# A change to a kernel

A Trainium2 kernel in raw Bass. Each change is traced through the code before it is run; then its result is given, and at the end why.

## The inputs

From the reference program:

~~~python
kernel_name = 'mk_perceiver_d2_seqx_r8_75a08e'
~~~

The reference program's inputs, by name, type and shape:

~~~text
x: float32 [8, 32, 256]
ctx_2048: float32 [8, 512, 256]
mask_BxS2_bk0: bool [8, 512]
L0_xattn_ln_w: float32 [256]
L0_xattn_ln_b: float32 [256]
L0_xattn_wq: float32 [2048, 256]
L0_xattn_wq_scale: float32 []
L0_xattn_q_in_scale: float32 [256]
L0_xattn_wqx: float32 [2048, 256]
L0_xattn_wqx_scale: float32 []
L0_xattn_qx_in_scale: float32 [256]
L0_xattn_wk: float32 [1024, 256]
L0_xattn_wk_scale: float32 []
L0_xattn_k_in_scale: float32 [256]
L0_xattn_wv: float32 [1024, 256]
L0_xattn_wv_scale: float32 []
L0_xattn_v_in_scale: float32 [256]
L0_xattn_w_kv_x: float32 [2048, 256]
L0_xattn_qln_w: float32 [128]
L0_xattn_qln_b: float32 [128]
L0_xattn_kln_w: float32 [128]
L0_xattn_kln_b: float32 [128]
L0_xattn_qxln_w: float32 [128]
L0_xattn_qxln_b: float32 [128]
L0_xattn_kxln_w: float32 [128]
L0_xattn_kxln_b: float32 [128]
L0_xattn_wproj: float32 [256, 4096]
L0_xattn_proj_w_scale: float32 []
L0_xattn_proj_in_scale: float32 []
L0_xattn_proj_smooth: float32 [4096]
L0_attn_Wxproj: float32 [129, 256]
L0_attn_Winproj: float32 [64, 256]
L0_attn_Woutproj: float32 [256, 64]
L0_attn_conv_w: float32 [256, 1, 4]
L0_attn_conv_b: float32 [256]
L0_attn_A_log: float32 [64]
L0_attn_D: float32 [256]
L0_ffn_Wr: float32 [256, 8]
L0_ffn_Wg: float32 [8, 256, 256]
L0_ffn_Wu: float32 [8, 256, 256]
L0_ffn_Wd: float32 [8, 256, 256]
L1_attn_Wq: float32 [256, 256]
L1_attn_Wk: float32 [256, 64]
L1_attn_Wv: float32 [256, 64]
L1_attn_Wo: float32 [256, 256]
L1_ffn_lut: float32 [16]
L1_ffn_gate_idx: int32 [688, 256]
L1_ffn_up_idx: int32 [688, 256]
L1_ffn_down_idx: int32 [256, 688]
~~~

## The kernel

This version passes the check below. Parts that the changes do not touch are left out, as marked.

~~~python
from contextlib import ExitStack
import concourse.bass as bass
from concourse import mybir
fp32 = mybir.dt.float32
fp32r = mybir.dt.float32r
bf16 = mybir.dt.bfloat16
u16 = mybir.dt.uint16
u8 = mybir.dt.uint8
i32 = mybir.dt.int32
ALU = mybir.AluOpType
ACT = mybir.ActivationFunctionType
AX = mybir.AxisListType.X
DS = bass.DynSlice
B, S, C, NK = 8, 32, 256, 512
T = B * S
TT, CT, KT = T // 128, C // 128, NK // 128
G, HPG, D = 8, 2, 128
NH = G * HPG
# ... lines 19 to 22 left out
SSM = 64
NE = 8
INTER, IPAD = 688, 768
IT = IPAD // 128
LUTN = 16
# ... lines 28 to 97 left out
def build(nc, io, out):
    ctx = ExitStack()
    with ctx:
# ... lines 101 to 103 left out
        def tensor(name, dtype):
            with ExitStack() as stack:
                if at[name]:
                    stack.enter_context(nc.sbuf_tensor(f"below_{name}_{dtype}", [128, at[name]], fp32))
                return stack.enter_context(nc.sbuf_tensor(f"{name}_{dtype}", [128, size[name]], dtype))
# ... lines 109 to 113 left out
        def sem(name):
            return ctx.enter_context(nc.semaphore(name))
# ... lines 116 to 128 left out
        def bank(n, *dims):
            v = PS[:, n * 512:(n + 1) * 512]
            if len(dims) == 2:
                return v[:, 0:dims[0] * dims[1]].rearrange("p (a b) -> p a b", a=dims[0])
            if len(dims) == 3:
                return v[:, 0:dims[0] * dims[1] * dims[2]].rearrange("p (a b c) -> p a b c", a=dims[0], b=dims[1])
            return v
# ... lines 136 to 149 left out
        st, mv = small(NH, 6), small(NH, 2)
        var, rs0, rs, nt = small(32), small(32), small(32), small(32)
# ... lines 152 to 169 left out
        h, hT = buf("h", TT, C), buf("hT", CT, T)
# ... lines 171 to 175 left out
        ln_var, ln_rstd, ln_done = sem("ln_var"), sem("ln_rstd"), sem("ln_done")
# ... lines 177 to 224 left out
        def stats(dve, step, n, srcs, k):
            for i, src in enumerate(srcs):
                last = nc.vector.bn_stats(st[:, i, :], src)
            step(last)
            for i in range(n):
                last = nc.vector.bn_aggr(mv[:, i, :], st[:, i, :])
            last.then_inc(ln_var, 1)
            dve.wait_ge(ln_rstd, k + 1)
        def act_rstd(act, step, n, k, src=None, scale=1.0):
# ... lines 234 to 293 left out
        def keep_clock(n, nb):
            for _ in range(n):
                nc.tensor.matmul(bank(nb), busy[:, 0:128], busy, start=True, stop=True)
        def loop_pe(pe, turn, mix_core, scores_core):
            def step(b, k, pair=None, prev=True, more=True, late_pair=None, scored=False):
                if not scored:
                    scores(b, k)
                if prev:
                    mix(b - 1, 1 - k, 0)
                maxima(b)
                if prev and more:
                    mix(b - 1, 1 - k, 1)
                    total(b - 1)
                    spread(b)
                elif prev:
                    mix(b - 1, 1 - k, 1, range(2))
                    spread(b)
                    mix(b - 1, 1 - k, 1, range(2, KT))
                    total(b - 1)
                else:
                    spread(b)
                if pair is not None:
                    values(pair, 0)
                    values(pair, 1)
                if late_pair is not None:
                    keys(b + 1, 1 - k, range(2))
                    values(late_pair, 0)
                    values(late_pair, 1)
                    keys(b + 1, 1 - k, range(2, KT))
                elif more:
                    keys(b + 1, 1 - k)
            def scores(b, k, tiles=range(KT)):
# ... lines 326 to 329 left out
                for t in tiles:
# ... lines 331 to 341 left out
                    lo = A_lo[:, b, :, :] if isinstance(b, int) else A_lo[:, DS(b, 1), :, :].rearrange(
                        "p o c m -> p (o c) m")
                    product(score_bank(b, t), k, t, A_hi, lo).then_inc(st_full, 1)
            def keys(b, k, tiles=range(KT)):
# ... lines 346 to 398 left out
            def project_core(parts):
                pe.wait_ge(ring_read["act"], reads("act", RING_AT["mix4"] + 4))
                o = bank(6, TT, C)
                for part in parts:
                    pe.wait_ge(wpc_split, part + 1)
                    pe.wait_ge(catc_ready, part + 1)
                    for i in range(4 * part, 4 * part + 4):
                        for j in range(TT):
                            cat = catc[:, i, j * 128:j * 128 + 128]
                            nc.tensor.matmul(o[:, j, :], cat, wpc_hi[:, i, :], start=i == 0 and j == 0, stop=False,
                                             skip_group_check=True)
                            last = nc.tensor.matmul(o[:, j, :], cat, wpc_lo[:, i, :], start=False, stop=i == NH - 1,
                                                    skip_group_check=True)
# ... lines 412 to 474 left out
            pe.wait_ge(sq_ready, 8 * B)
# ... lines 476 to 489 left out
        def split_A(act, b):
            if b:
                act.wait_ge(st_full, 4 * b)
            nc.scalar.activation(A_hi, A[:, b, :, :], ACT.Copy).then_inc(A_hi_ready, 1)
        def loop_act(act, self_step, read_queries, core_exponentials, smooth):
            def split_context(b, k):
                act.wait_ge(ld_ctxT[k], 8 * (b - k) + 16)
                nc.scalar.activation(ctx_hi[k], ctxT[k], ACT.Copy).then_inc(ctx_hi_ready, 1)
# ... lines 498 to 516 left out
            def step(b, k, prev=True, more=True, next_context=True):
                if b == 0:
                    squares(1, 1, 0)
                if more:
                    split_A(act, b + 1)
                if b:
                    for m in range(3):
                        leaf(act, b - 1, m)
                if prev and more:
                    inverse(b - 1)
                if next_context:
                    split_context(b + 2, k)
                if more:
                    for t in range(1 if b == 0 else 0, KT):
                        squares(b + 1, 1 - k, t)
                    key_rstd(b + 1, 1 - k)
                exponentials(b, k)
                if prev and not more:
                    inverse(b - 1)
# ... lines 536 to 568 left out
            nc.scalar.activation(nt[:, 31:32], nt[:, 0:1], ACT.Copy).then_inc(loop_over, 1)
        LUT_STEPS = 6
        def leaf(act, k, m):
            if k == 0:
                act.wait_ge(bits_ready, m + 1)
            elif k == 1:
                act.wait_ge(lut_term, m + 1)
            else:
                act.wait_ge(lut_added[m], 16 * (k - 1))
            nc.scalar.activation(lutt[:, m, :], low_bit[:, m, :], ACT.Identity, scale=lut_gap[:, k:k + 1],
                                 bias=col("lut", 2 * k)).then_inc(lut_leaf, 1)
        def term(dve, k, m):
            dve.wait_ge(lut_leaf, 3 * k + m + 1)
            nc.vector.scalar_tensor_tensor(lutt[:, m, :] if k else lutw[:, m, :], idx[:, m, :], float(2 * k),
                                           lutt[:, m, :], ALU.is_equal, ALU.mult).then_inc(lut_term, 1)
# ... lines 584 to 587 left out
        def loop_pool(pool, self_step):
            pool.wait_ge(proj_full, 6)
            for m in range(3):
                pool.dma_start(idx[:, m, :], io["idx"][:, m, :]).then_inc(ld_idx[m], 16)
# ... lines 592 to 598 left out
            nc.gpsimd.memset(nt[:, 30:31], 0.0).then_inc(loop_over, 1)
        def lo_of_A(dve, b):
            dve.wait_ge(A_hi_ready, b + 1)
            nc.vector.tensor_tensor(A_lo[:, b, :, :], A[:, b, :, :], A_hi, ALU.subtract).then_inc(A_split, 1)
        def lo_of_context(dve, b, k):
            dve.wait_ge(ctx_hi_ready, b + 1)
            nc.vector.tensor_tensor(ctx_lo[k], ctxT[k], ctx_hi[k], ALU.subtract).then_inc(ctx_split, 1)
# ... lines 606 to 612 left out
        def loop_dve(dve, self_step, quantize_core):
# ... lines 614 to 629 left out
            def split_weights():
                for i in range(4):
                    dve.wait_ge(wpx_hi_ready, i + 1)
                    nc.vector.tensor_tensor(wpx_lo[:, 4 * i:4 * i + 4, :], wpx[:, 4 * i:4 * i + 4, :],
                                            wpx_hi[:, 4 * i:4 * i + 4, :], ALU.subtract).then_inc(wpx_split, 1)
            def step(b, k, pair=None, next_context=True, late_pair=None):
                score_tiles(b, k)
                if b == 1:
                    add_core()
                    low_bits(dve, self_step, 2)
                    even_part(2)
                    lo_of_context(dve, 2, 0)
                    dve.wait_ge(bits_ready, 3)
                if b > 1:
                    lo_of_A(dve, b + 1)
                sums(b - 1, 1 - k)
                maxima(b)
                if b == 1:
                    lo_of_A(dve, 2)
                term(dve, b - 1, 0)
                shift(b, k)
                normalise(b - 1, 1 - k)
                if pair is not None:
                    read_values(pair, 0)
                    quantize_values(pair, 0)
                if next_context:
                    lo_of_context(dve, b + 2, k)
                if b == 4:
                    split_weights()
                term(dve, b - 1, 1)
                if pair is not None:
                    read_values(pair, 1)
                    quantize_values(pair, 1)
                term(dve, b - 1, 2)
                if late_pair is not None:
                    for hf in range(2):
                        read_values(late_pair, hf)
                        quantize_values(late_pair, hf)
                key_scale(b + 1, 1 - k)
            def low_of_core_weights(i):
                dve.wait_ge(wpc_hi_ready, i + 1)
                nc.vector.tensor_tensor(wpc_lo[:, 4 * i:4 * i + 4, :], wpc[:, 4 * i:4 * i + 4, :],
                                        wpc_hi[:, 4 * i:4 * i + 4, :], ALU.subtract).then_inc(wpc_split, 1)
# ... lines 673 to 712 left out
            def maxima(b):
# ... lines 714 to 716 left out
                nc.vector.tensor_tensor(mshift, mbeta, offset[:, b, :], ALU.subtract).then_inc(m_ready, 1)
# ... lines 718 to 753 left out
            nc.vector.memset(nt[:, 29:30], 0.0).then_inc(v_read, 1)
# ... lines 755 to 769 left out
            def quantize_heads(b, nb, heads):
# ... lines 771 to 780 left out
                nc.vector.tensor_tensor(catx[:, heads, b * S:(b + 1) * S], y.rearrange("p (a q) -> p a q", a=n),
                                        m.rearrange("p (a q) -> p a q", a=n), ALU.subtract).then_inc(catx_ready, 1)
# ... lines 783 to 800 left out
            nc.vector.memset(nt[:, 29:30], 0.0).then_inc(loop_over, 1)
        keysT_all, keys_all = buf("keysT", CT, B, NK), buf("keys", B, KT, C)
        o_ = [0]
        def ssm(*dims):
# ... lines 805 to 810 left out
        w_ssm, w_ssmo = buf("ssmw", CT, 4 * SSM), buf("ssmw", C, skip=4 * CT * SSM)[0:SSM, :]
        hpad, xc = buf("hpad", CT, B, S + 3), ssm(CT, T)
        diagD, diag_tap = buf("mask", CT, 128), buf("mask", 4, 128, skip=CT * 128)
        sx, sy, sz, su, sa = (ssm(T)[0:SSM, :] for _ in range(5))
        wr = buf("ssmw", CT, NE, skip=4 * CT * SSM + C)
        assert o_[0] <= 2 * 2 * CT * T, o_
        wgu = [buf(name, 2, CT * C, skip=2 * k * CT * C) for name in ("gu_a", "gu_b") for k in range(2)]
        wdn = buf("down", NE, CT * C)
        wgu_lo = [buf(name, 2, CT * C, skip=2 * k * CT * C, dtype=fp32r) for name in ("gu_a", "gu_b") for k in range(2)]
        wgu_hi = [buf("gu_hi", 2, CT * C, skip=2 * k * CT * C, dtype=fp32r) for k in range(2)]
        hT_hi, hT_lo = buf("hT_hi", CT, T, dtype=fp32r), buf("hT_lo", CT, T, dtype=fp32r)
        hT_hi_ready, hT_split, gu_hi_ready, gu_split = (sem(n) for n in (
# ... lines 823 to 832 left out
        def rot(*dims):
# ... lines 834 to 847 left out
        sgf, hm = buf("ffn", IT, T), buf("ffn", IT, T, skip=IT * T)
        ld_w = {n: sem("ld_" + n) for n in ("ssm", "keysT", "keys", "mask", "rot")}
        ld_e, ld_down = [sem(f"ld_experts{n}") for n in range(4)], sem("ld_down")
        first_ready, x_ready, turned, hT_ready, taps_ready, hpad_zero, padded, conv_full, conv_copied = (sem(n) for n in (
            "first_ready", "x_ready", "turned", "hT_ready", "taps_ready", "hpad_zero", "padded", "conv_full", "conv_copied"))
        ssm_p, conv_ready, ssm_x, soft_in, soft_out, decay, hm_ready, ssm_out_full = (sem(n) for n in (
            "ssm_p", "conv_ready", "ssm_x", "soft_in", "soft_out", "decay", "hm_ready", "ssm_out_full"))
        route_full, gap_ready, gap_tanh, gu_full, silu_ready, act_ready, down_full, moe_added = (sem(n) for n in (
            "route_full", "gap_ready", "gap_tanh", "gu_full", "silu_ready", "act_ready", "down_full", "moe_added"))
        mask_ready, sc_full, sc_shift, sc_exp, pt_full, pt_ready, read_full = (sem(n) for n in (
            "mask_ready", "sc_full", "sc_shift", "sc_exp", "pt_full", "pt_ready", "read_full"))
        qkv_full, rot_ready, v_ready, rsc_full, rsc_shift, rsc_exp, rp_ready, rmix_full, oT_ready, wo_full = (
            sem(n) for n in ("qkv_full", "rot_ready", "v_ready", "rsc_full", "rsc_shift", "rsc_exp", "rp_ready",
                             "rmix_full", "oT_ready", "wo_full"))
# ... lines 862 to 888 stand in the diff
            for j in range(TT):
                for b4 in range(4):
                    sp.dma_start(mask_raw[32 * b4:32 * b4 + 32, j, :],
                                 io["mask"][4 * j + b4:4 * j + b4 + 1, :].broadcast_to([32, NK // 4])).then_inc(ld_w["mask"], 16)
            sp.wait_ge(proj_out, 2)
            for b in range(B):
# ... lines 895 to 904 stand in the diff
            sp.dma_start(wv_r, io["wv_rot"]).then_inc(ld_w["rot"], 16)
            sp.dma_start(wo_r, io["wo_rot"]).then_inc(ld_w["rot"], 16)
            for j in range(TT):
                sp.wait_ge(x_ready, XC["ffn"] + j)
                sp.dma_start(out[:, j, :], x[:, j, :]).then_inc(stored, 16)
            sp.wait_ge(stored, 16 * TT)
        def tail_pe(pe):
            def turn_half(k, j):
                pe.wait_ge(ln_done, 2 * k + j)
                for c in range(CT):
                    last = nc.tensor.transpose(bank(TURNED[k, j], CT, 128)[:, c, :], h[:, j, c * 128:c * 128 + 128], ident)
                last.then_inc(turned, 1)
            def half(j):
                return slice(j * 128, j * 128 + 128)
# ... lines 919 to 930 left out
            pe.wait_ge(ld_w["ssm"], 48)
# ... lines 932 to 935 left out
            turn_half(1, 1)
            project_half(bank(2), 0, 0)
            pe.wait_ge(hT_ready, 1)
# ... lines 939 to 943 left out
            nc.tensor.matmul(bank(0)[0:SSM, 0:T], w_ssm[:, 0, 3 * SSM:4 * SSM], xc[:, 0, :], start=True, stop=False)
            pe.wait_ge(conv_copied, 1)
            nc.tensor.matmul(bank(0)[0:SSM, 0:T], w_ssm[:, 1, 3 * SSM:4 * SSM], xc[:, 1, :], start=False, stop=True)\
                .then_inc(ssm_x, 1)
            for c in range(CT):
# ... lines 949 to 998 stand in the diff
                k = n % 2
                pe.wait_ge(act_ready, n + 1)
                if n > 1:
                    pe.wait_ge(moe_added, n)
                o = bank(4 + k, TT, C)
                for j in halves:
                    for m in range(CT):
# ... lines 1006 to 1026 stand in the diff
                    for b in range(4 * j, 4 * j + 4):
                        q0 = 32 * (b % 4)
                        last = nc.tensor.matmul(bank(SCORED[j])[q0:q0 + 32, :], hT[:, c, b * S:b * S + S], keysT_all[:, c, b, :],
                                                start=c == 0, stop=c == CT - 1, skip_group_check=True)
                last.then_inc(sc_full, 1)
            def turn_probs(j):
                pe.wait_ge(sc_exp, j + 1)
                for t in range(KT):
                    last = nc.tensor.transpose(bank(PROBED[j], KT, 128)[:, t, :], pr[:, j, t * 128:t * 128 + 128], ident)
                last.then_inc(pt_full, 1)
            def read_mix(j):
                pe.wait_ge(pt_ready_act, j + 1)
                for t in range(KT):
                    for b in range(4 * j, 4 * j + 4):
                        q0 = 32 * (b % 4)
                        last = nc.tensor.matmul(bank(READ[j])[q0:q0 + 32, 0:C], pT[:, j, t * 128 + q0:t * 128 + q0 + 32],
                                                keys_all[:, b, t, :], start=t == 0, stop=t == KT - 1,
# ... lines 1044 to 1061 stand in the diff
                t = slice(128 * j, 128 * j + 128)
                pe.wait_ge(hT_ready, 6 + j)
                for a in range(2):
                    for c in range(CT):
                        last = nc.tensor.matmul(bank(KEYED[j], 4, 128)[:, a, :], wk_r[:, a * CT + c, :], hT[:, c, t],
                                                start=c == 0, stop=c == CT - 1)
                last.then_inc(qkv_full, 1)
                for a in range(4):
                    for c in range(CT):
                        last = nc.tensor.matmul(bank(ASKED[j], 4, 128)[:, a, :], wq_r[:, c, a * 128:(a + 1) * 128],
                                                hT[:, c, t], start=c == 0, stop=c == CT - 1)
                last.then_inc(qkv_full, 1)
                for c in range(CT):
                    last = nc.tensor.matmul(bank(VALUED[j])[:, 0:256], hT[:, c, t], wv_r[:, c, :],
# ... lines 1076 to 1108 left out
            pe.wait_ge(ld_w["rot"], 64)
# ... lines 1110 to 1131 left out
            def ffn_down(j, p):
                i0, i1 = FFN_PARTS[p]
                pe.wait_ge(ffn_ready, 2 * j + p + 1)
                for i in range(i0, i1):
                    last = nc.tensor.matmul(bank(SUMMED[j])[:, 0:C], hm[:, i, j * 128:j * 128 + 128],
                                            lutw[:, 2, i * C:(i + 1) * C], start=i == 0, stop=i == IT - 1,
                                            skip_group_check=True)
# ... lines 1139 to 1142 left out
            for m in range(2):
                pe.wait_ge(lut_added[m], 16 * (LUTN // 2 - 1))
            pe.wait_ge(hT_ready, 8)
# ... lines 1146 to 1150 left out
            pe.wait_ge(lut_added[2], 16 * (LUTN // 2 - 1))
# ... lines 1152 to 1154 left out
            pe.wait_ge(hT_ready, 9)
# ... lines 1156 to 1161 left out
        def tail_act(act, step):
            act.wait_ge(st_full, 32)
            for c in range(CT):
                nc.scalar.activation(diagD[:, c, :], ident, ACT.Copy, scale=col("ssm_d", c))
            for k in range(4):
                last = nc.scalar.activation(diag_tap[:, k, :], ident, ACT.Copy, scale=col("conv_w", 4 + k))
# ... lines 1168 to 1171 left out
            nc.scalar.activation(hpad[:, :, 0:4, 3:S + 3], bank(TURNED[1, 0], CT, 4, S), ACT.Copy).then_inc(padded, 1)
            step(nc.scalar.activation(negA[0:SSM, :], col("a_log")[0:SSM, :], ACT.Exp))
            step(nc.scalar.activation(negA[0:SSM, :], negA[0:SSM, :], ACT.Copy, scale=-1.0))
            act.wait_ge(ssm_p, 1)
            step(nc.scalar.activation(sy, bank(3)[0:SSM, 0:T], ACT.Abs))
            step(nc.scalar.activation(sy, sy, ACT.Exp, scale=-1.0))
            nc.scalar.activation(sy, sy, ACT.Ln, bias=ones[0:SSM, 0:1]).then_inc(soft_out, 1)
            act.wait_ge(conv_full, 1)
            nc.scalar.activation(xc[:, 1, :], bank(4)[:, 0:T], ACT.Identity, bias=col("conv_b", 1)).then_inc(conv_copied, 1)
            act.wait_ge(soft_in, 1)
# ... lines 1182 to 1193 stand in the diff
                act.wait_ge(hT_ready, 2 + j)
                nc.scalar.activation(hT_hi[:, :, t], hT[:, :, t], ACT.Copy).then_inc(hT_hi_ready, 1)
            def silu(n):
# ... lines 1197 to 1213 stand in the diff
                nc.scalar.activation(pr[:, j, :], pr[:, j, :], ACT.Exp, scale=-1.0, bias=amax[:, j:j + 1],
                                     accum_out=asum[:, j:j + 1]).then_inc(sc_exp, 1)
            def copy_probs(j):
                act.wait_ge(pt_full, j + 1)
                nc.scalar.activation(pT[:, j, :], bank(PROBED[j]), ACT.Copy).then_inc(pt_ready_act, 1)
            def copy_values(j):
                act.wait_ge(qkv_full, 3 * j + 3)
                nc.scalar.activation(vr[:, j, :], bank(VALUED[j])[:, 0:256], ACT.Copy).then_inc(v_ready, 1)
# ... lines 1222 to 1240 left out
            def ffn_silus(j, p):
                t = slice(128 * j, 128 * j + 128)
                i0, i1 = FFN_PARTS[p]
# ... lines 1244 to 1251 left out
        def tail_pool(pool, step):
            def deviations_of(n, halves):
                pool.wait_ge(ln_var, n + 1)
                step(nc.gpsimd.tensor_scalar(var[:, halves], mv[:, halves, 1], EPS, None, ALU.add))
                nc.gpsimd.tensor_tensor(rs[:, halves], var[:, halves], minus_half[:, halves], ALU.pow).then_inc(ln_rstd, 1)
            step(nc.gpsimd.memset(minus_half, -0.5))
# ... lines 1258 to 1264 stand in the diff
            step(nc.gpsimd.tensor_copy(mask, mask_u8))
            nc.gpsimd.tensor_scalar(negm, mask, -1.0, 1e30 * C ** 0.5, ALU.add, ALU.mult).then_inc(mask_ready, 1)
# ... lines 1267 to 1280 stand in the diff
            def first_normal(j):
                dve.wait_ge(ln_rstd, 7 + j)
                nc.vector.tensor_scalar(h[:, j, :], x[:, j, :], mv[:, j, 0:1], rs[:, j:j + 1], ALU.subtract, ALU.mult)\
                    .then_inc(ln_done, 1)
            def pad_second_half():
                dve.wait_ge(turned, 2)
                nc.vector.tensor_copy(hpad[:, :, 4:8, 3:S + 3], bank(TURNED[1, 1], CT, 4, S)).then_inc(hT_ready, 1)
            def read_turned(j):
                dve.wait_ge(turned, 3 + j)
                nc.vector.tensor_copy(hT[:, :, j * 128:j * 128 + 128], bank(TURNED[2, j], CT, 128)).then_inc(hT_ready, 1)
# ... lines 1291 to 1295 left out
            nc.vector.scalar_tensor_tensor(x[:, 1, :], bank(1)[:, 0:C], pscale, x[:, 1, :], ALU.mult, ALU.add)\
                .then_inc(x_ready, 1)
            dve.wait_ge(x_ready, XC["proj"])
# ... lines 1299 to 1305 left out
            dve.wait_ge(hT_ready, 1)
            xcv = xc[:, 0, :].rearrange("p (b s) -> p b s", b=B)
# ... lines 1308 to 1320 left out
            step(nc.vector.tensor_tensor(su, su, bank(0)[0:SSM, 0:T], ALU.mult))
            dve.wait_ge(decay, 1)
            step(nc.vector.tensor_tensor_scan(sy, sa, su, 0.0, ALU.mult, ALU.add))
            dve.wait_ge(ssm_p, 3)
            nc.vector.tensor_tensor(sz, sy, bank(7)[0:SSM, 0:T], ALU.mult).then_inc(hm_ready, 1)
            def lo_of_experts(e):
# ... lines 1327 to 1342 stand in the diff
                dve.wait_ge(route_full, 1)
                iota = const("iota")[:, 0:NE].unsqueeze(1).broadcast_to([128, TT, NE])
                step(nc.vector.tensor_scalar(iota8, iota, float(NE), None, ALU.add))
                step(nc.vector.tensor_copy(logit, bank(7, TT, NE)))
            def route_best(k):
                step(nc.vector.tensor_reduce(top[:, k, :], logit, AX, ALU.max))
                step(nc.vector.tensor_tensor(eq, logit, over(top[:, k, :]), ALU.is_equal))
                step(nc.vector.scalar_tensor_tensor(cand, eq, -float(NE), iota8, ALU.mult, ALU.add))
                step(nc.vector.tensor_reduce(best[:, k, :], cand, AX, ALU.min))
                step(nc.vector.tensor_tensor(oh[k], cand, over(best[:, k, :]), ALU.is_equal))
                if k == 0:
                    step(nc.vector.scalar_tensor_tensor(logit, oh[k], -3.0e38, logit, ALU.mult, ALU.add))
                else:
                    nc.vector.tensor_tensor(gate2[:, 1, :], top[:, 1, :], top[:, 0, :], ALU.subtract).then_inc(gap_ready, 1)
            def route_weights():
# ... lines 1358 to 1361 left out
                step(nc.vector.tensor_tensor(mixt, oh[1], over(prob[:, 1, :]), ALU.mult))
                nc.vector.tensor_tensor(mixw, mixw, mixt, ALU.add).then_inc(moe_added, 1)
            def activate(n):
                k, t = n % 2, tokens(ITEMS[n][1])
# ... lines 1366 to 1372 stand in the diff
                e, halves = ITEMS[n]
                k = n % 2
                dve.wait_ge(down_full, n + 1)
                dve.wait_ge(moe_added, n + 1)
                o = bank(4 + k, TT, C)
                for j in halves:
                    last = nc.vector.scalar_tensor_tensor(x[:, j, :], o[:, j, :], mixw[:, j, e:e + 1], x[:, j, :],
# ... lines 1380 to 1390 stand in the diff
                dve.wait_ge(turned, 2 * k - 1 + j)
                nc.vector.tensor_copy(hT[:, :, 128 * j:128 * j + 128], bank(TURNED[k, j], CT, 128)).then_inc(hT_ready, 1)
# ... lines 1393 to 1430 stand in the diff
                                               ALU.min, amax[:, j:j + 1]).then_inc(sc_shift, 1)
            def read_weights(j):
                dve.wait_ge(sc_exp, j + 1)
                step(nc.vector.reciprocal(asum[:, j:j + 1], asum[:, j:j + 1]))
                step(nc.vector.tensor_tensor(asum[:, j:j + 1], asum[:, j:j + 1], attends[:, j:j + 1], ALU.mult))
            def add_read(j):
                dve.wait_ge(read_full, j + 1)
# ... lines 1438 to 1443 stand in the diff
            add_read(0)
            half_stats(4, 0)
            read_weights(1)
            half_normal(4, 0)
            read_half(4, 0)
            add_read(1)
            half_stats(4, 1)
            half_normal(4, 1)
            def rotate_keys(j):
                t = slice(128 * j, 128 * j + 128)
# ... lines 1454 to 1459 left out
            def rotate_queries(j):
                t = slice(128 * j, 128 * j + 128)
# ... lines 1462 to 1465 left out
            def rotary_shift(j):
# ... lines 1467 to 1471 left out
                nc.vector.tensor_tensor(rs_[:, m, :], rs_[:, m, :], amax[:, m].unsqueeze(2).broadcast_to([128, 16, 32]),
                                        ALU.subtract).then_inc(rsc_shift, 1)
# ... lines 1474 to 1483 left out
            def add_rotary(j):
                dve.wait_ge(wo_full, j + 1)
                nc.vector.tensor_tensor(x[:, j, :], x[:, j, :], bank(PROJECTED[j])[:, 0:C], ALU.add).then_inc(x_ready, 1)
# ... lines 1487 to 1517 left out
            for j in range(TT):
                dve.wait_ge(ffn_out, j + 1)
                nc.vector.tensor_tensor(x[:, j, :], x[:, j, :], bank(SUMMED[j])[:, 0:C], ALU.add).then_inc(x_ready, 1)
        block = ctx.enter_context(nc.Block())
        @block.sync
        def _(sp):
            sp.dma_start(x, io["x"]).then_inc(ld_x, 16)
            sp.dma_start(vec, io["vectors"]).then_inc(ld_vec, 16)
            sp.dma_start(consts, io["consts"]).then_inc(ld_const, 16)
            sp.dma_start(wkn[:, 0:1024], io["wk_nat"][:, 0:1024]).then_inc(ld_wkn, 16)
            sp.dma_start(wkn[:, 1024:2048], io["wk_nat"][:, 1024:2048]).then_inc(ld_wkn_end, 16)
            sp.dma_start(wch[0][:, :, 0:512], io["chunks"][0][:, :, 0:512]).then_inc(ld_begin, 16)
            sp.dma_start(wch[0][:, :, 512:1024], io["chunks"][0][:, :, 512:1024]).then_inc(ld_chunk[0], 16)
            sp.dma_start(wch[1], io["chunks"][1]).then_inc(ld_chunk[1], 16)
            sp.dma_start(wkT, io["wkT"]).then_inc(ld_wkT, 16)
            for n in range(2, NCH):
                sp.wait_ge(proj_full, 4 * (n - 1))
                sp.dma_start(wch[n % 2], io["chunks"][n]).then_inc(ld_chunk[n % 2], 16)
                if n == 3:
                    for b in range(2):
                        sp.dma_start(ctxT[b], io["ctxT"][b]).then_inc(ld_ctxT[b], 16)
                        sp.dma_start(keysr[b], io["ctx"][b]).then_inc(ld_ctx[b], 16)
                    sp.dma_start(wvT, io["wvT"]).then_inc(ld_wvT, 16)
            sp.wait_ge(ring_full, RING_AT["scores3"] + 1)
            sp.dma_start(wpc, io["wproj"][:, 0:NH, :]).then_inc(ld_wpc, 16)
            def load_ctxT(b, k):
                sp.wait_ge(st_full, 4 * b - 4)
                sp.dma_start(ctxT[k], io["ctxT"][DS(b, 1)].rearrange("o p c n -> (o p) c n")).then_inc(ld_ctxT[k], 16)
            def load_ctx(b, k):
                sp.wait_ge(pctx, 2 * b - 2)
                sp.dma_start(keysr[k], io["ctx"][DS(b, 1)].rearrange("o p c n -> (o p) c n")).then_inc(ld_ctx[k], 16)
            load_ctxT(2, 0)
            load_ctxT(3, 1)
            for i in range(1, 3):
# ... lines 1552 to 1555 left out
                if i == 1:
                    sp.dma_start(wpx, io["wproj"][:, NH:2 * NH, :]).then_inc(ld_wpx, 16)
# ... lines 1558 to 1561 left out
        def _(pe):
# ... lines 1563 to 1572 left out
            pe.wait_ge(ln_done, 1)
# ... lines 1574 to 1676 left out
        def _(act):
# ... lines 1678 to 1680 left out
            def read_ring(name, i, dst, **kw):
                u = RING_AT[name] + i
                act.wait_ge(ring_full, u + 1)
                nc.scalar.activation(dst, bank(4 + u % 4, *dst.shape[1:]) if len(dst.shape) > 2 else bank(4 + u % 4),
                                     ACT.Copy, **kw).then_inc(ring_read["act"], 1)
# ... lines 1686 to 1721 left out
            act.wait_ge(ln_var, 1)
            step(nc.scalar.activation(rs0[:, 0:TT], mv[:, 0:TT, 1], ACT.Ln, scale=1.0 + EPS, bias=eps_twice))
            nc.scalar.activation(rs0[:, 0:TT], rs0[:, 0:TT], ACT.Exp, scale=-0.5).then_inc(ln_rstd, 1)
            act.wait_ge(x_read, 1)
            nc.scalar.activation(lnT, bank(3, CT, T), ACT.Copy).then_inc(lnT_kept, 1)
# ... lines 1727 to 1747 left out
            nc.scalar.activation(ctx_hi[0], ctxT[0], ACT.Copy).then_inc(ctx_hi_ready, 1)
# ... lines 1749 to 1753 left out
            nc.scalar.activation(wk_hi, wkT, ACT.Copy).then_inc(wk_hi_ready, 1)
# ... lines 1755 to 1766 left out
            def smooth(n):
# ... lines 1768 to 1776 left out
                nc.scalar.activation(nt[:, 31:32], nt[:, 0:1], ACT.Copy).then_inc(ring_read["act"], 4)
# ... lines 1778 to 1788 left out
        def _(dve):
# ... lines 1790 to 1797 left out
            last.then_inc(ln_var, 1)
            dve.wait_ge(ln_var, 1)
            step(nc.vector.tensor_scalar(var[:, 0:TT], mv[:, 0:TT, 1], 1.0 + EPS, EPS * EPS, ALU.mult, ALU.add))
            dve.wait_ge(ln_rstd, 1)
# ... lines 1802 to 1805 left out
            last.then_inc(ln_done, 1)
# ... lines 1807 to 1837 left out
            def center_key_weights():
                nc.vector.tensor_tensor(key_heads, key_heads, key_means.unsqueeze(2).broadcast_to([128, CT * G, D]),
                                        ALU.subtract).then_inc(wk_centered, 1)
# ... lines 1841 to 1959 left out
def kernel(**inputs):
# ... lines 1961 to 1993 left out
    ctx = a["ctx_2048"]
# ... lines 1995 to 2028 left out
    io, sent = {}, {}
    for name, v in arrays.items():
        v = np.ascontiguousarray(v)
        sent["in_" + name] = v
        io[name] = nc.dram_tensor("in_" + name, v.shape, mybir.dt.from_np(v.dtype), kind="ExternalInput").ap()
# ... lines 2034 to 2037 left out
~~~

## The check

Each version is built for the chip and then run in the instruction-level simulator with its race detector on. The run must end, and the outputs must be finite and agree with the reference within bounds. A version can fail by a data race, a semaphore race, a deadlock, NaN or inf, wrong values, a read of memory that it has not written, or a refusal by the build. The simulator fills memory that was never written with NaN and refuses most reads of bytes that still belong to an earlier tile.

## Change 1, to the kernel above

~~~diff
--- before.py
+++ after.py
@@ -862,27 +862,28 @@
         ffn_full, ffn_silu, ffn_ready, ffn_out, stored = (sem(n) for n in (
             "ffn_full", "ffn_silu", "ffn_ready", "ffn_out", "stored"))
         oT_ready_act, pt_ready_act = sem("oT_ready_act"), sem("pt_ready_act")
-        XC = {"proj": 1, "ssm": 2, "moe": 3, "read": 5, "rot": 7, "ffn": 9}
-        ITEMS = [(e, (0, 1)) for e in range(NE - 2)] + [(e, (j,)) for j in range(TT) for e in (NE - 2, NE - 1)]
+        XC = {"proj": 1, "ssm": 2, "moe": 4, "read": 6, "rot": 8, "ffn": 10}
+        WHOLE = NE - 3
+        ITEMS = [(e, (0,)) for e in range(WHOLE, NE)] + [(e, (0, 1)) for e in range(WHOLE)] + [
+            (e, (1,)) for e in range(WHOLE, NE)]
+        FIRST = NE - WHOLE
         def tokens(halves):
             return slice(128 * halves[0], 128 * halves[-1] + 128)
-        def same_place(n):
-            return n - 2 if n < 8 else n - 4
         def gate_bank(n):
-            return {8: 6, 9: 0}.get(n, 2 * (n % 2))
-        TURNED = {(1, 0): 5, (1, 1): 6, (2, 0): 6, (2, 1): 3, (3, 0): 2, (3, 1): 3, (4, 0): 4, (4, 1): 3, (5, 0): 1, (5, 1): 1}
+            return 2 * (n % 2)
+        TURNED = {(1, 0): 5, (1, 1): 6, (2, 0): 6, (2, 1): 3, (3, 0): 6, (3, 1): 7, (4, 0): 4, (4, 1): 3, (5, 0): 1, (5, 1): 1}
         SCORED, PROBED, READ, KEYED, ASKED, VALUED = (6, 7), (0, 1), (2, 3), (6, 1), (7, 2), (0, 3)
         MIXED, PROJECTED = ((0, 1, 2, 3), (4, 5, 6, 7)), (0, 4)
         HIDDEN, SUMMED = ((2, 3, 6, 7), (0, 4, 2, 3)), (5, 6)
-        FFN_PARTS = ((0, 4), (4, 6))
+        FFN_PARTS, SSM_OUT = ((0, 4), (4, 6)), (5, 1)
         def tail_sync(sp):
             sp.wait_ge(st_full, 28)
             sp.dma_start(w_ssm, io["ssm_in"]).then_inc(ld_w["ssm"], 16)
             sp.dma_start(w_ssmo, io["ssm_out"]).then_inc(ld_w["ssm"], 16)
             sp.dma_start(wr, io["router"]).then_inc(ld_w["ssm"], 16)
             sp.wait_ge(kx_full, 64)
-            for e in range(4):
-                sp.dma_start(wgu[e], io["gate_up"][e]).then_inc(ld_e[e], 16)
+            for n in range(4):
+                sp.dma_start(wgu[n], io["gate_up"][ITEMS[n][0]]).then_inc(ld_e[n], 16)
             sp.wait_ge(st_full, 32)
             sp.dma_start(wdn, io["down"]).then_inc(ld_down, 16)
             sp.wait_ge(loop_over, 3)
@@ -895,10 +896,11 @@
                 sp.dma_start(keysT_all[:, :, b, :], io["ctxT"][b]).then_inc(ld_w["keysT"], 16)
             for b in range(4):
                 sp.dma_start(keys_all[:, b, :, :], io["ctx"][b]).then_inc(ld_w["keys"], 16)
-            for e in range(4, NE):
-                sp.wait_ge(gu_full, 2 * (e - 4) + 2)
-                sp.dma_start(wgu[e - 4], io["gate_up"][e]).then_inc(ld_e[e - 4], 16)
-                sp.dma_start(keys_all[:, e, :, :], io["ctx"][e]).then_inc(ld_w["keys"], 16)
+            for n in range(4, len(ITEMS)):
+                sp.wait_ge(gu_full, 2 * (n - 4) + 2)
+                sp.dma_start(wgu[n % 4], io["gate_up"][ITEMS[n][0]]).then_inc(ld_e[n % 4], 16)
+                if n < B:
+                    sp.dma_start(keys_all[:, n, :, :], io["ctx"][n]).then_inc(ld_w["keys"], 16)
             sp.wait_ge(x_ready, XC["moe"] + 1)
             sp.dma_start(wq_r, io["wq_rot"]).then_inc(ld_w["rot"], 16)
             sp.dma_start(wk_r.rearrange("p (a c) n -> p a c n", a=2), io["wk_rot"]).then_inc(ld_w["rot"], 16)
@@ -949,50 +951,47 @@
                 last = nc.tensor.matmul(bank(7)[0:SSM, 0:T], w_ssm[:, c, SSM:2 * SSM], hpad[:, c, :, 3:S + 3],
                                         start=c == 0, stop=c == CT - 1)
             last.then_inc(ssm_p, 1)
-            o = bank(5, TT, C)
             for j in range(TT):
                 for c in range(CT):
-                    nc.tensor.matmul(o[:, j, c * 128:c * 128 + 128], xc[:, c, j * 128:j * 128 + 128],
-                                     diagD[:, c, :], start=j == 0 and c == 0, stop=False, skip_group_check=True)
+                    nc.tensor.matmul(bank(SSM_OUT[j])[:, c * 128:c * 128 + 128], xc[:, c, j * 128:j * 128 + 128],
+                                     diagD[:, c, :], start=c == 0, stop=False, skip_group_check=True)
             pe.wait_ge(hm_ready, 1)
             for j in range(TT):
-                last = nc.tensor.matmul(o[:, j, :], sz[:, j * 128:j * 128 + 128], w_ssmo, start=False, stop=True,
-                                        skip_group_check=True)
-            last.then_inc(ssm_out_full, 1)
-            keep_clock(15, 6)
+                nc.tensor.matmul(bank(SSM_OUT[j])[:, 0:C], sz[:, j * 128:j * 128 + 128], w_ssmo, start=False, stop=True,
+                                 skip_group_check=True).then_inc(ssm_out_full, 1)
+            keep_clock(13, 6)
             turn_half(2, 0)
-            turn_half(2, 1)
             keep_clock(2, 2)
-            pe.wait_ge(hT_ready, 3)
-            o = bank(7, TT, NE)
-            for j in range(TT):
-                for c in range(CT):
-                    last = nc.tensor.matmul(o[:, j, :], hT[:, c, j * 128:j * 128 + 128], wr[:, c, :],
-                                            start=c == 0, stop=c == CT - 1)
-            last.then_inc(route_full, 1)
+            def route():
+                o = bank(7, TT, NE)
+                for j in range(TT):
+                    for c in range(CT):
+                        last = nc.tensor.matmul(o[:, j, :], hT[:, c, j * 128:j * 128 + 128], wr[:, c, :],
+                                                start=c == 0, stop=c == CT - 1)
+                last.then_inc(route_full, 1)
             def gate_up(n):
                 e, halves = ITEMS[n]
-                k, t = n % 2, tokens(halves)
+                t = tokens(halves)
                 split = len(halves) == 2
                 if split:
                     pe.wait_ge(gu_split, e + 1)
                 else:
-                    pe.wait_ge(ld_e[e % 4], 32)
+                    pe.wait_ge(ld_e[n % 4], 16 * (n // 4 + 1))
                 if n > 1:
-                    pe.wait_ge(act_ready, 7 if n == 9 else n - 1)
+                    pe.wait_ge(act_ready, n - 1)
                 for i in range(2):
                     o = bank(gate_bank(n) + i, CT, T)
                     for m in range(CT):
                         for c in range(CT):
                             w = slice(c * C + m * 128, c * C + m * 128 + 128)
                             if not split:
-                                last = nc.tensor.matmul(o[:, m, t], wgu[e % 4][:, i, w], hT[:, c, t], start=c == 0,
+                                last = nc.tensor.matmul(o[:, m, t], wgu[n % 4][:, i, w], hT[:, c, t], start=c == 0,
                                                         stop=c == CT - 1)
                                 continue
-                            nc.tensor.matmul(o[:, m, t], wgu_hi[k][:, i, w], hT_hi[:, c, t], start=c == 0, stop=False)
-                            nc.tensor.matmul(o[:, m, t], wgu_hi[k][:, i, w], hT_lo[:, c, t], start=False, stop=False)
-                            last = nc.tensor.matmul(o[:, m, t], wgu_lo[e % 4][:, i, w], hT_hi[:, c, t],
-                                                    start=False, stop=c == CT - 1)
+                            hi, lo = wgu_hi[e % 2][:, i, w], wgu_lo[n % 4][:, i, w]
+                            nc.tensor.matmul(o[:, m, t], hi, hT_hi[:, c, t], start=c == 0, stop=False)
+                            nc.tensor.matmul(o[:, m, t], hi, hT_lo[:, c, t], start=False, stop=False)
+                            last = nc.tensor.matmul(o[:, m, t], lo, hT_hi[:, c, t], start=False, stop=c == CT - 1)
                     last.then_inc(gu_full, 1)
             def down(n):
                 e, halves = ITEMS[n]
@@ -1006,21 +1005,20 @@
                         last = nc.tensor.matmul(o[:, j, :], am[k][:, m, j * 128:j * 128 + 128],
                                                 wdn[:, e, m * C:(m + 1) * C], start=m == 0, stop=m == CT - 1)
                 last.then_inc(down_full, 1)
-            pe.wait_ge(hT_split, 2)
+            pe.wait_ge(hT_ready, 2)
             gate_up(0)
+            turn_half(2, 1)
+            pe.wait_ge(hT_ready, 3)
             gate_up(1)
+            route()
             pe.wait_ge(ld_down, 16)
             down(0)
-            for n in range(2, 7):
+            gate_up(2)
+            down(1)
+            pe.wait_ge(hT_split, 2)
+            for n in range(FIRST, len(ITEMS) - 1):
                 gate_up(n)
                 down(n - 1)
-            gate_up(7)
-            gate_up(8)
-            down(6)
-            down(7)
-            gate_up(9)
-            down(8)
-            down(9)
             def read_scores(j):
                 pe.wait_ge(hT_ready, 4 + j)
                 for c in range(CT):
@@ -1044,18 +1042,18 @@
                                                 skip_group_check=True)
                 last.then_inc(read_full, 1)
             turn_half(3, 0)
-            keep_clock(2, 0)
+            gate_up(len(ITEMS) - 1)
             pe.wait_ge(ld_w["keysT"], 16 * B)
             read_scores(0)
+            down(len(ITEMS) - 2)
+            down(len(ITEMS) - 1)
+            turn_probs(0)
             turn_half(3, 1)
-            keep_clock(2, 0)
             read_scores(1)
-            turn_probs(0)
             pe.wait_ge(ld_w["keys"], 16 * B)
-            pe.wait_ge(moe_added, 11)
-            keep_clock(3, 4)
             read_mix(0)
             turn_probs(1)
+            pe.wait_ge(moe_added, len(ITEMS) + 1)
             keep_clock(3, 4)
             read_mix(1)
             def rotary_inputs(j):
@@ -1182,12 +1180,12 @@
             later = [a.rearrange("p (b s) -> p b s", b=B)[:, :, 1:S] for a in (sa, sx)]
             nc.scalar.activation(later[0], later[1], ACT.Exp, scale=negA[0:SSM, :]).then_inc(decay, 1)
             def hi_of_experts(e):
-                act.wait_ge(ld_e[e % 4], 16 * (e // 4 + 1))
+                n = e + FIRST
+                act.wait_ge(ld_e[n % 4], 16 * (n // 4 + 1))
                 if e > 1:
-                    act.wait_ge(gu_full, 2 * e - 2)
-                nc.scalar.activation(wgu_hi[e % 2], wgu[e % 4], ACT.Copy).then_inc(gu_hi_ready, 1)
+                    act.wait_ge(gu_full, 2 * n - 2)
+                nc.scalar.activation(wgu_hi[e % 2], wgu[n % 4], ACT.Copy).then_inc(gu_hi_ready, 1)
             hi_of_experts(0)
-            hi_of_experts(1)
             nc.scalar.preload_act_table(ACT.Silu)
             for j in range(TT):
                 t = slice(128 * j, 128 * j + 128)
@@ -1197,17 +1195,17 @@
                 k, t = n % 2, tokens(ITEMS[n][1])
                 act.wait_ge(gu_full, 2 * n + 1)
                 if n > 1:
-                    act.wait_ge(act_ready, same_place(n) + 1)
+                    act.wait_ge(act_ready, n - 1)
                 nc.scalar.activation(sg[k][:, :, t], bank(gate_bank(n), CT, T)[:, :, t], ACT.Silu).then_inc(silu_ready, 1)
             for n in range(len(ITEMS)):
                 silu(n)
-                if n + 2 < NE - 2:
-                    hi_of_experts(n + 2)
-                if 1 <= n <= 3:
-                    leaf(act, LUTN // 2 - 1, n - 1)
-                if n == 1:
+                if n == 0:
                     act.wait_ge(gap_ready, 1)
                     nc.scalar.activation(gate2[:, 0, :], gate2[:, 1, :], ACT.Tanh, scale=0.5).then_inc(gap_tanh, 1)
+                if 0 < n + 2 - FIRST < WHOLE:
+                    hi_of_experts(n + 2 - FIRST)
+                if FIRST <= n < FIRST + 3:
+                    leaf(act, LUTN // 2 - 1, n - FIRST)
             nc.scalar.preload_act_table_set("natural_log_exp_and_others")
             def read_exponentials(j):
                 act.wait_ge(sc_shift, j + 1)
@@ -1258,7 +1256,8 @@
             add_terms(pool, LUT_STEPS)
             for j in range(TT):
                 deviations_of(6 + j, slice(j, j + 1))
-            deviations_of(8, slice(0, TT))
+            for j in range(TT):
+                deviations_of(8 + j, slice(j, j + 1))
             pool.wait_ge(ld_w["mask"], 16 * B)
             pool.wait_ge(proj_out, 2)
             pool.wait_ge(gu_full, 7)
@@ -1267,14 +1266,8 @@
             add_terms(pool, LUT_STEPS + 1)
             for k in (3, 4, 5):
                 for j in range(TT):
-                    deviations_of(2 * k + 3 + j, slice(j, j + 1))
+                    deviations_of(2 * k + 4 + j, slice(j, j + 1))
         def tail_dve(dve, step):
-            def norm():
-                dve.wait_ge(x_ready, XC["ssm"])
-                stats(dve, step, TT, [x[:, j, :] for j in range(TT)], 8)
-                for j in range(TT):
-                    nc.vector.tensor_scalar(h[:, j, :], x[:, j, :], mv[:, j, 0:1], rs[:, j:j + 1],
-                                            ALU.subtract, ALU.mult).then_inc(ln_done, 1)
             def first_stats(j):
                 step(nc.vector.bn_stats(st[:, j, :], x[:, j, :]))
                 nc.vector.bn_aggr(mv[:, j, :], st[:, j, :]).then_inc(ln_var, 1)
@@ -1327,16 +1320,22 @@
                 dve.wait_ge(gu_hi_ready, e + 1)
                 nc.vector.tensor_tensor(wgu_lo[e % 4], wgu[e % 4], wgu_hi[e % 2], ALU.subtract).then_inc(gu_split, 1)
             lo_of_experts(0)
-            dve.wait_ge(ssm_out_full, 1)
-            nc.vector.tensor_tensor(x, x, bank(5, TT, C), ALU.add).then_inc(x_ready, 1)
-            norm()
-            read_turned(0)
-            read_turned(1)
             for j in range(TT):
-                t = slice(128 * j, 128 * j + 128)
-                dve.wait_ge(hT_hi_ready, 1 + j)
-                nc.vector.tensor_tensor(hT_lo[:, :, t], hT[:, :, t], hT_hi[:, :, t], ALU.subtract).then_inc(hT_split, 1)
-            lo_of_experts(1)
+                dve.wait_ge(ssm_out_full, j + 1)
+                nc.vector.tensor_tensor(x[:, j, :], x[:, j, :], bank(SSM_OUT[j])[:, 0:C], ALU.add).then_inc(x_ready, 1)
+                dve.wait_ge(x_ready, XC["ssm"] + j)
+                step(nc.vector.bn_stats(st[:, j, :], x[:, j, :]))
+                nc.vector.bn_aggr(mv[:, j, :], st[:, j, :]).then_inc(ln_var, 1)
+            for j in range(TT):
+                dve.wait_ge(ln_rstd, 9 + j)
+                nc.vector.tensor_scalar(h[:, j, :], x[:, j, :], mv[:, j, 0:1], rs[:, j:j + 1], ALU.subtract, ALU.mult)\
+                    .then_inc(ln_done, 1)
+                read_turned(j)
+            def lo_of_inputs():
+                for j in range(TT):
+                    t = slice(128 * j, 128 * j + 128)
+                    dve.wait_ge(hT_hi_ready, 1 + j)
+                    nc.vector.tensor_tensor(hT_lo[:, :, t], hT[:, :, t], hT_hi[:, :, t], ALU.subtract).then_inc(hT_split, 1)
             def over(a):
                 return a.unsqueeze(2).broadcast_to([128, TT, NE])
             def route_logits():
@@ -1366,7 +1365,7 @@
                 dve.wait_ge(silu_ready, n + 1)
                 dve.wait_ge(gu_full, 2 * n + 2)
                 if n > 1:
-                    dve.wait_ge(down_full, same_place(n) + 1)
+                    dve.wait_ge(down_full, n - 1)
                 nc.vector.scalar_tensor_tensor(am[k][:, :, t], sg[k][:, :, t], 7.0, bank(gate_bank(n) + 1, CT, T)[:, :, t],
                                                ALU.min, ALU.mult).then_inc(act_ready, 1)
             def add_expert(n):
@@ -1380,11 +1379,11 @@
                                                           ALU.mult, ALU.add)
                 last.then_inc(moe_added, 1)
             def half_stats(k, j):
-                dve.wait_ge(x_ready, 2 * k - 3 + j)
+                dve.wait_ge(x_ready, 2 * k - 2 + j)
                 step(nc.vector.bn_stats(st[:, j, :], x[:, j, :]))
                 nc.vector.bn_aggr(mv[:, j, :], st[:, j, :]).then_inc(ln_var, 1)
             def half_normal(k, j):
-                dve.wait_ge(ln_rstd, 2 * k + 4 + j)
+                dve.wait_ge(ln_rstd, 2 * k + 5 + j)
                 nc.vector.tensor_scalar(h[:, j, :], x[:, j, :], mv[:, j, 0:1], rs[:, j:j + 1], ALU.subtract, ALU.mult)\
                     .then_inc(ln_done, 1)
             def read_half(k, j):
@@ -1393,38 +1392,35 @@
             route_logits()
             route_best(0)
             activate(0)
-            lo_of_experts(2)
+            route_best(1)
             activate(1)
-            route_best(1)
-            lo_of_experts(3)
+            lo_of_inputs()
             route_weights()
             add_expert(0)
-            for n in range(2, 7):
+            activate(2)
+            lo_of_experts(1)
+            add_expert(1)
+            for n in range(FIRST, FIRST + WHOLE):
                 activate(n)
-                if n + 2 < NE - 2:
-                    lo_of_experts(n + 2)
+                if n + 2 - FIRST < WHOLE:
+                    lo_of_experts(n + 2 - FIRST)
                 add_expert(n - 1)
-                if n < 5:
-                    term(dve, LUT_STEPS + 1, n - 2)
-                if n == 4:
+                if n < FIRST + 3:
+                    term(dve, LUT_STEPS + 1, n - FIRST)
+                if n == FIRST + 3:
                     dve.wait_ge(mask_ready, 1)
                     step(nc.vector.tensor_reduce(attends, mask, AX, ALU.max))
-            activate(7)
-            activate(8)
-            add_expert(6)
-            add_expert(7)
-            dve.wait_ge(moe_added, 9)
+            n = FIRST + WHOLE
+            activate(n)
+            add_expert(n - 1)
+            dve.wait_ge(moe_added, n + 1)
             nc.vector.memset(nt[:, 29:30], 0.0).then_inc(x_ready, 1)
             half_stats(3, 0)
-            activate(9)
-            add_expert(8)
+            activate(n + 1)
             half_normal(3, 0)
-            add_expert(9)
-            dve.wait_ge(moe_added, 11)
-            nc.vector.memset(nt[:, 29:30], 0.0).then_inc(x_ready, 1)
+            add_expert(n)
             read_half(3, 0)
-            half_stats(3, 1)
-            half_normal(3, 1)
+            activate(n + 2)
             def masked_scores(j):
                 dve.wait_ge(sc_full, j + 1)
                 nc.vector.tensor_tensor_reduce(pr[:, j, :], bank(SCORED[j]), negm[:, j, :], -(C ** -0.5), 3.0e38, ALU.add,
@@ -1438,6 +1434,12 @@
                 nc.vector.scalar_tensor_tensor(x[:, j, :], bank(READ[j])[:, 0:C], asum[:, j:j + 1], x[:, j, :],
                                                ALU.mult, ALU.add).then_inc(x_ready, 1)
             masked_scores(0)
+            add_expert(n + 1)
+            add_expert(n + 2)
+            dve.wait_ge(moe_added, n + 4)
+            nc.vector.memset(nt[:, 29:30], 0.0).then_inc(x_ready, 1)
+            half_stats(3, 1)
+            half_normal(3, 1)
             read_half(3, 1)
             masked_scores(1)
             read_weights(0)
~~~

### Trace

1. Hunks in order.
   - Constants: `XC` gains one count from "moe" on. `ITEMS` is rebuilt, `same_place` is dropped, `gate_bank` becomes 2*(n%2), `TURNED` for k=3 moves to banks 6 and 7, and `SSM_OUT` is (5, 1).
   - `tail_sync`: `wgu[n % 4]` is loaded with expert `ITEMS[n][0]`, on `ld_e[n % 4]`.
   - `tail_pe`: SSM output in banks 5 and 1; `route()`; `gate_up` indexes `wgu[n % 4]`, `wgu_lo[n % 4]` and `wgu_hi[e % 2]`; new issue order.
   - `tail_act`: `hi_of_experts` uses n = e + FIRST; `silu` waits and the loop are re-indexed.
   - `tail_pool`: `deviations_of` per half, with counts raised by one.
   - `tail_dve`: per-half SSM add, statistics and normalise; `lo_of_inputs`; new order of activate, add and lo calls. The body of `lo_of_experts` appears only as context lines.

2. Items. NE = 8, so WHOLE = 5 and FIRST = 3. Items 0, 1, 2 are experts 5, 6, 7 on half 0. Items 3 to 7 are experts 0 to 4 on both halves. Items 8, 9, 10 are experts 5, 6, 7 on half 1. The length is 11.
   Slots n % 4: slot 0 holds expert 5, then 1 (n=4), then 5 (n=8). Slot 1 holds 6, 2 (n=5), 6. Slot 2 holds 7, 3, 7. Slot 3 holds 0 (n=3), then 4 (n=7).

3. Do the `x_ready` counts still agree? The projection gives 1, the two SSM adds give 2 and 3, and the memset after `moe_added` gives 4, which `half_stats(3, 0)` awaits as 2*3-2 = 4. The second memset gives 5. `add_read` gives 6 and 7, matching XC["read"] = 6. Rotary gives 8 and 9, the ffn 10 and 11. The counts are consistent.

4. `ln_var` and `ln_rstd`: Pool's `deviations_of(8 + j)` waits for 9 and 10, and DVE waits `ln_rstd` 9 + j. For k=3, Pool uses 10 + j and waits 11 + j; `half_normal(3, j)` waits 11 + j. The two sides meet.

5. `turned` and `hT_ready`: `turn_half(2, 0)` brings `turned` to 3, `read_turned(0)` waits 3 and gives `hT_ready` 2, and PE's `gate_up(0)` waits 2. Next `turn_half(2, 1)` gives 4, `read_turned(1)` gives `hT_ready` 3, and PE waits for 3. There is no cycle here.

6. Can `gate_up(0)` overwrite bank 1 before DVE reads `SSM_OUT[1]`? DVE does both SSM adds before the `ln_rstd` waits and `read_turned(0)`. The second add's completion is also awaited by `dve.wait_ge(x_ready, XC["ssm"] + j)`. PE waits `hT_ready` 2, which comes later, so bank 1 is free by then.

7. Is there a wait cycle at the start? ACT, after `silu(0)`, waits `gap_ready` 1. DVE gives it in `route_best(1)`, after `activate(0)`, which needs `silu(0)` and `gu_full` 2. `route_full` comes from PE after `gate_up(1)`, which needs only `hT_ready` 3 and the load. `gate_up(2)` waits `act_ready` 1. `gate_up(3)` waits `act_ready` 2 and `gu_split` 1. `down(2)` waits `moe_added` 2, given by `add_expert(0)`. No deadlock in the early trips.

8. Splitting of weights, expert 0. `hi_of_experts(0)` has n = 3: it waits `ld_e[3]` >= 16 and writes `wgu_hi[0]` from `wgu[3]`. Does the low part follow the same slot? The DVE lines are `dve.wait_ge(gu_hi_ready, e + 1)` and `nc.vector.tensor_tensor(wgu_lo[e % 4], wgu[e % 4], wgu_hi[e % 2], ALU.subtract)`. With e = 0 they read `wgu[0]` and write `wgu_lo[0]`. Slot 0 holds expert 5, not expert 0.
   `wgu_lo` and `wgu` are both built from "gu_a"/"gu_b" with equal skips, so they are the same bytes. The instruction therefore replaces expert 5's weights by expert 5 minus hi(expert 0).

9. Is that DVE access ordered after the DMA into slot 0? The DMA signals `ld_e[0]`. DVE waits only `gu_hi_ready` 1, behind which stands ACT's wait on `ld_e[3]`. No printed line waits on `ld_e[0]` before this point; PE's wait for it is in `gate_up(0)`, later. All four loads come from the SP queue, but the Trainium skill's DMA page states that completion on one issuing queue is not FIFO. So no wait on the load's own semaphore stands between the DMA write of `wgu[0]` and the DVE read and write of it.

10. Would a detector that treated one queue as ordered still object? Take expert 1. `hi_of_experts(1)` has n = 4: it waits `ld_e[0]` >= 32 and `gu_full` >= 6 and reads slot 0. `lo_of_experts(1)` then reads and writes slot 1.
    Meanwhile SP, on its n = 5 trip, waits only `gu_full` >= 2*1+2 = 4 and starts the load of expert 2 into `wgu[1]`, signalled on `ld_e[1]`. DVE reaches `lo_of_experts(1)` after `activate(2)`, which needs `gu_full` 6, and after `gu_hi_ready` 2. Neither implies `ld_e[1]` at 32, and SP's load does not wait for DVE. The load is issued after the n = 4 load that ACT awaited, so not even queue order protects it. Two writers meet on slot 1.

11. A middle trip repeats it: `lo_of_experts(2)` touches slot 2, whose n = 6 load waits `gu_full` 6, whereas `hi_of_experts(2)` waits `ld_e[1]` >= 32. Last trip: e = 4, `lo_of_experts(4)` touches slot 0, where the n = 8 load of expert 5 waits `gu_full` 10. The same mismatch applies there.

12. Values, were the accesses ordered by luck: `gate_up(0)` would use damaged expert 5 weights. `gate_up(3)` would read `wgu_lo[3]`, which still holds the full weights of expert 0, adding roughly hi*x twice. The result would be wrong as well, but only at the final comparison.

13. Remaining places, briefly. ACT's `wgu_hi[e % 2]` reuse waits `gu_full` 2n-2, which covers item n-2, the last reader on PE. DVE's read of that buffer for e-2 precedes through `gu_split`, awaited by that item's `gate_up`. `hT_lo` is guarded by `pe.wait_ge(hT_split, 2)`. Bank 6 for `TURNED[(3, 0)]` and then `SCORED[0]` is protected by `hT_ready` 4. Space does not grow.

14. Weighing: the counts and early waits hold, but `lo_of_experts` kept the old slot index while loads, high parts and matmuls moved by FIRST. One consequence is an unordered DVE access to a slot being filled by DMA, which holds independently of queue order in step 10. The wrong values of step 12 would appear only at the end. A data race is the expected first failure, with wrong values second should the detector stay silent.

Verdict before the run: it fails with a data race (chance of passing: 2 in 100).

### Result

The version read memory that it had not written, or went out of bounds.

~~~text
RuntimeError: Attempt to read data for sbuf tensor gu_a_dt.float32 (id: 38) accessed memory that's potentially conflicting with
  - gu_a_dt.float32r (line 108, 
~~~

## Trying a fix

Step 8 found it: `lo_of_experts(0)` writes `wgu_lo[0]`, the float32r view of gu_a, over expert 5. The read through gu_a's float32 view is most likely `gate_up(0)` on `wgu[0]`. The low part must use slot `(e + FIRST) % 4`; the message is cut after "line 108,".

~~~diff
--- before.py
+++ after.py
@@ -1319,5 +1319,6 @@
             def lo_of_experts(e):
                 dve.wait_ge(gu_hi_ready, e + 1)
-                nc.vector.tensor_tensor(wgu_lo[e % 4], wgu[e % 4], wgu_hi[e % 2], ALU.subtract).then_inc(gu_split, 1)
+                n = e + FIRST
+                nc.vector.tensor_tensor(wgu_lo[n % 4], wgu[n % 4], wgu_hi[e % 2], ALU.subtract).then_inc(gu_split, 1)
             lo_of_experts(0)
             for j in range(TT):
~~~

Experts 0 to 4 are now split in slots 3, 0, 1, 2, 3, where ACT waited for the load and `gate_up` reads the low part. Each reload of a slot waits for the `gu_full` of its previous item, so it follows that split. Counts and space stay unchanged. The remaining risk is a second fault in the new bank order or in left-out aliases, which the first stop would have hidden. Chance of passing: 83 in 100.

The patched version passed the check.

The run confirms that the slot index was the only cause the check stopped at. It does not show which read was refused, and the patched version was not run on a chip. The patch cures the fault and gives up nothing. In the forecast, "so it follows that split" holds for the reloads n = 7 to 10; those for n = 4 to 6 follow the unsplit items 0 to 2.

## Why change 1 failed

The check's own statement decides: most reads of bytes that still belong to an earlier tile are refused, before any value is compared. Before the change loads, high parts, low parts and matmuls all used `e % 4`, and a DMA refilled a slot before an unsplit item read it. A chip has no such ownership check, but by the code, where the load of slot 0 had landed before `lo_of_experts(0)`, `gate_up(0)` would multiply by expert 5 minus the high part of expert 0 (not run).

The trace in hindsight. Step 12 followed the damaged bytes to `gate_up(0)` but said that the result would be wrong "only at the final comparison". It assumed that a read of overwritten bytes yields only a wrong number. `def tensor(name, dtype)` makes `f"{name}_{dtype}"`, so `wgu` and `wgu_lo` are separate tensors, and the unsplit branch reads one after a write through the other.

By the same rule, step 12's second case would likely be refused as well: `gate_up(3)` reads `wgu_lo[3]` over bytes that the DMA wrote through `wgu[3]`.

The slot 1 overlap in step 10 follows from the code and the DMA page, but this result does not report it. Step 10 is wrong that `hi_of_experts(1)` waits for `gu_full` 6: `if e > 1` skips that wait for e = 1, which leaves the overlap as it is. Step 14 ranked a data race first without asking what the ownership check does at `gate_up(0)`. The patched version does not have this overlap: `gu_hi_ready` there stands behind the load semaphore of the same slot that `lo_of_experts` touches.

To carry over. When a change shifts which slot holds which weights, check that every producer and reader uses the new index. Where two dtype views share bytes, find the first read under a name other than the last writer's, since this simulator refuses most such reads before any values are compared.
